# A change to a kernel

A Trainium2 kernel in raw Bass for eight cores. Each change is traced through the code before it is run; then its result is given, and at the end why.

## The inputs

The reference program's inputs, by name, type and shape, before any split over the cores:

~~~text
L0_attn_x: float32 [2, 1024, 128]
L0_attn_W_qkv: float32 [128, 384]
L0_attn_b_qkv: float32 [384]
L0_attn_W_proj: float32 [128, 128]
L0_attn_b_proj: float32 [128]
L0_ffn_gate_w: float32 [128, 16]
L0_ffn_gate_b: float32 [16]
L0_ffn_shared_wg: float32 [128, 64]
L0_ffn_shared_wu: float32 [128, 64]
L0_ffn_shared_wd: float32 [64, 128]
L0_ffn_experts_wg: float32 [16, 128, 64]
L0_ffn_experts_wu: float32 [16, 128, 64]
L0_ffn_experts_wd: float32 [16, 64, 128]
~~~

## The kernel

This version passes the check below. Parts that the changes do not touch are left out, as marked.

~~~python
from contextlib import ExitStack
import numpy as np
from concourse import mybir
F32 = mybir.dt.float32
F32R = mybir.dt.float32r
BF16 = mybir.dt.bfloat16
ALU = mybir.AluOpType
ACT = mybir.ActivationFunctionType
AX_X = mybir.AxisListType.X
CORES = 8
P = 128
B, T, C = 2, 1024, 128
H = 16
DH = C // H
E = 16
I = 64
NCH = E // 2
N = NCH + 1
EPS = 1e-5
SHARING = CORES // B
OWN = T // SHARING
NT = T // P
NI = OWN // P
SLAB = 512
NS = T // SLAB
TPS = SLAB // P
BANK = 512
# ... lines 28 to 39 stand in the diff
def slopes():
    start = 2.0 ** (-(2.0 ** -(np.log2(H) - 3)))
    return np.array([start * start ** i for i in range(H)], np.float32)
# ... lines 43 to 51 left out
def key_columns(core):
    pos = order_of(core)
    at = np.concatenate([pos[:SLAB], pos[:OWN], pos[SLAB:]])
# ... lines 55 to 57 left out
def key_column(p, s, i):
    if p == 1:
        return AGAIN + OWN + s * P
    return (AGAIN if s < NI and i == 0 else 0) + s * P
def positions(core):
    sl = slopes().astype(np.float64)
    pos = order_of(core)
    first = pos[:OWN].min()
# ... lines 66 to 82 stand in the diff
    d = np.abs(np.arange(P)[:, None] - np.arange(P)[None, :])
    table = -0.5 * sl[None, :, None] * d[:, None, :]
    sel = np.zeros((SEL, NCH, 2, I), bf)
# ... lines 86 to 93 left out
EARLY = {"identity": P, "gate_w": E, "gate_b": E}
# ... lines 95 to 97 left out
def lay_out(w):
    early = {"identity": np.eye(P, dtype=np.float32), "gate_w": w["gate_w"], "gate_b": np.tile(w["gate_b"], (P, 1))}
    late = {
        "w_q": w["W_qkv"][:, :C], "w_k": w["W_qkv"][:, C:2 * C], "w_v": w["W_qkv"][:, 2 * C:], "w_proj": w["W_proj"],
        "b_q": np.tile(w["b_qkv"][:C], (P, 1)), "b_k": w["b_qkv"][C:2 * C].reshape(C, 1),
        "b_v": np.tile(w["b_qkv"][2 * C:], (P, 1)), "b_proj": np.tile(w["b_proj"], (P, 1)),
# ... lines 104 to 114 left out
def columns(array, widths):
    views, at = [], 0
# ... lines 117 to 125 left out
DEPTH2 = 4
RING = 4
HID = 3
# ... lines 129 to 137 stand in the diff
    with ExitStack() as ctx:
        def sem(name):
            return ctx.enter_context(nc.semaphore(name))
        def sb(name, cols, dt=F32):
            return ctx.enter_context(nc.sbuf_tensor(name, [P, cols], dt))[:, :]
# ... lines 143 to 146 left out
        ident, gate_w, gate_b = columns(early, EARLY)
# ... lines 148 to 167 left out
        silu = [silu_all[:, k * SLAB:(k + 1) * SLAB] for k in range(HID)]
        hid = [hid_all[:, k * SLAB:(k + 1) * SLAB] for k in range(HID)]
        gated = [sb(f"gated{k}", SLAB) for k in range(2)]
        hid_parts = [[sb(f"hidden_{k}{c}", SLAB, F32R) for c in range(RING)] for k in ("high", "low")]
# ... lines 172 to 191 stand in the diff
        recip = sb("recip", NI * NG * GH).rearrange("p (g i j) -> p g i j", g=NG, i=NI)
        junk = silu_all[:, 0:2 * SLAB].rearrange("p (n t) -> p n t", n=2)
        y_sb = gated[0].rearrange("p (n t) -> p n t", n=2)
        y_first = hid_all[:, 0:NG * NI * GH * DV].rearrange("p (g i j k) -> p g i j k", g=NG, i=NI, j=GH)
# ... lines 196 to 200 left out
        ps = ctx.enter_context(nc.psum_tensor("psum", [P, 8 * BANK], F32))
        bank = [ps[:, b * BANK:(b + 1) * BANK] for b in range(8)]
        gate_ps, up_ps, wt_ps, aux_ps, shared_ps, out_ps = bank[0:2], bank[2:4], bank[4], bank[5], bank[6], bank[7]
        tile_ps, score_ps, acc_ps = bank[0:2], bank[2:4], (bank[4], bank[7])
        yt_ps, mx_ps = aux_ps[:, 0:NI * GH * JW], bank[6][:, 0:OWN]
# ... lines 206 to 208 left out
        early_s, late_s, select_s, ident_bf_s = sem("early"), sem("late"), sem("select"), sem("identity_bf_in")
        raw_s = [sem(f"raw_weights_{k}") for k in range(4)]
        rows_init_s, zeros_s = sem("rows_init"), sem("zeros")
# ... lines 212 to 216 left out
        v_zeros_s, v_more_zeros_s, v_ones_s = sem("v_zeros"), sem("v_more_zeros"), sem("v_ones")
        class Norm:
            def __init__(self, nth, nth_low, tile, tiles, bank_, turned, turned_low, loaded=None):
                self.nth, self.nth_low, self.tile, self.tiles, self.loaded = nth, nth_low, tile, tiles, loaded
                cols = slice(tiles.start * P, tiles.stop * P)
# ... lines 222 to 226 left out
        class Ffn:
            def __init__(self, name, ns, width, norms):
# ... lines 229 to 231 left out
                (self.logits_s, self.z_s, self.tanh_s, self.link_s, self.chosen_s, self.split_s, self.parts_s,
                 self.wt_ps_s, self.wt_s, self.gate_s, self.silu_s, self.up_s, self.gated_s, self.w_s, self.hid_s,
                 self.high_s, self.low_s, self.down_s, self.sum_s, self.turned_s, self.half_s, self.x_s) = (
                    sem(f"{name}_{k}") for k in (
# ... lines 236 to 240 left out
        norm1 = [Norm(s, s, s * TPS, tiles_of(s), (aux_ps, out_ps)[s], xT[0], xT[1], x_in_s[s]) for s in range(NS)]
        norm2 = [Norm(NS + s, None, NT + s * TPS, tiles_of(s), aux_ps, xT2, None) for s in range(NS)]
        norm3 = Norm(2 * NS, NS, 2 * NT, range(NI), aux_ps, xT[0], xT[1])
# ... lines 244 to 257 stand in the diff
        x_bias_s, proj_turned_s, proj_yt_s, proj_s, x_proj_s = (
            sem("x_bias"), sem("proj_turned"), sem("proj_yT"), sem("proj"), sem("x_proj"))
        store_s = sem("store")
        def piece(raw, w, at, size, rows=P):
            return raw, w[0][0:rows, at:at + size], w[1][0:rows, at:at + size]
        PIECES = [piece(raw_gu[:, 0:GU_FIRST], w_gu, 0, GU_FIRST), piece(raw_sd, w_dn, NCH * C, C, I),
                  piece(raw_dn, w_dn, 0, NCH * C), piece(raw_gu[:, GU_FIRST:], w_gu, GU_FIRST, GU - GU_FIRST)]
# ... lines 265 to 272 stand in the diff
            return up_ps[e % 2] if F is ffn1 else bank[e % DEPTH2][:, OWN:2 * OWN]
        def weights_of(F, e):
            return wt_ps if F is ffn1 else (wt_ps, aux_ps)[e % 2][:, 0:OWN]
# ... lines 276 to 289 left out
        def split_hidden(eng, F, n, done):
            rows = rows_of(n % N)
            eng.wait_ge(F.high_s, n + 1)
            eng.tensor_tensor(hid_parts[1][n % RING][rows, 0:F.width], hid[n % HID][rows, 0:F.width],
                              hid_parts[0][n % RING][rows, 0:F.width].bitcast(F32), ALU.subtract).then_inc(done, 1)
        with nc.Block() as block:
            @block.sync
            def _(sp):
                def load_decay(g):
                    at = g % DECAYS * GH
# ... lines 300 to 318 stand in the diff
                sp.dma_start(raw_gu[:, 0:GU_FIRST], d["gate_up"][:, 0:GU_FIRST]).then_inc(raw_s[0], 16)
                sp.dma_start(ident_bf, d["identity_bf"]).then_inc(ident_bf_s, 16)
                sp.dma_start(select[0:SEL], d["select"]).then_inc(select_s, 16)
                sp.dma_start(raw_sd, d["shared_down"]).then_inc(raw_s[1], 16)
                sp.dma_start(raw_dn, d["down"]).then_inc(raw_s[2], 16)
                sp.dma_start(raw_gu[:, GU_FIRST:], d["gate_up"][:, GU_FIRST:]).then_inc(raw_s[3], 16)
# ... lines 325 to 331 stand in the diff
                    load_decay(g)
                for g in range(NG):
                    load_group(0, g)
                for g in range(NG):
                    load_group(1, g)
                    if g < DECAYS:
                        sp.wait_ge(tile_free_s, (g + 1) * SLABS_TILES)
# ... lines 339 to 343 left out
            def _(pool):
# ... lines 345 to 360 left out
                def split_query():
                    q = q_all.rearrange("p (t c) -> p t c", c=COPIES)
                    pool.wait_ge(q_full_s, 1)
                    pool.wait_ge(rows_init_s, 32)
                    pool.tensor_copy(q[:, :, 0:3:2].bitcast(F32R),
                                     q_full.unsqueeze(2).to_broadcast([P, OWN, 2])).then_inc(q_high_s, 1)
                    pool.wait_ge(q_high_s, 1)
# ... lines 368 to 382 stand in the diff
                    pool.tensor_copy(high.bitcast(F32R), tops).then_inc(top_link_s, 1)
                    pool.wait_ge(top_link_s, G + 1)
                    pool.tensor_tensor(low, tops, high, ALU.subtract).then_inc(top_parts_s, 1)
# ... lines 386 to 396 stand in the diff
                    pool.memset(decay_all[:, n * quarter:(n + 1) * quarter], 0.0).then_inc(zeros_s, 1)
                def scale_first(g):
# ... lines 399 to 413 left out
                                   ALU.subtract).then_inc(gate_low_s, 1)
                inverse_deviation(norm1[1])
# ... lines 416 to 422 stand in the diff
                for n in range(NS * N - 1):
                    if n == 12:
                        inverse_deviation(norm2[0])
                        minus_mean(0)
                    split_hidden(pool, ffn1, n, ffn1.low_s)
                    if n == 4:
                        pool.wait_ge(v_zeros_s, 1)
                        pool.wait_ge(v_more_zeros_s, 1)
                        pool.memset(v_heads[:, :, :, DH:DV], 1.0).then_inc(v_ones_s, 1)
                    if n == 5:
                        pool.wait_ge(late_s, 16)
                        pool.tensor_scalar(b_q, b_q, SCALE, None, ALU.mult)
                        pool.tensor_scalar(w_q, w_q, SCALE, None, ALU.mult).then_inc(scaled_q_s, 1)
                    if n == 15:
# ... lines 437 to 462 stand in the diff
                        delta(G + 1 - NG)
                inverse_deviation(norm3)
                for n in range(N - 1):
                    split_hidden(pool, ffn2, n, ffn2.low_s)
            @block.scalar
            def _(act):
# ... lines 469 to 475 left out
                def normalise(s):
                    L = norm2[s]
# ... lines 478 to 489 left out
                def silu_of(F, n):
                    s, c = divmod(n, N)
                    rows = rows_of(c)
# ... lines 493 to 500 left out
                def hidden_high(F, n):
                    rows = rows_of(n % N)
# ... lines 503 to 505 left out
                    act.activation(hid_parts[0][n % RING][rows, 0:F.width], hid[n % HID][rows, 0:F.width],
                                   ACT.Copy).then_inc(F.high_s, 1)
                def sum_out(F, s):
                    act.wait_ge(F.down_s, (s + 1) * N)
                    if s > 0:
                        act.wait_ge(F.turned_s, s)
                    act.activation(out_sb[:, 0:F.width], out_ps[:, 0:F.width], ACT.Copy).then_inc(F.sum_s, 1)
                def keys_high(s):
                    act.wait_ge(k_ps_s, s + 1)
                    if s > 0:
# ... lines 516 to 535 stand in the diff
                        act.wait_ge(y_turned_s, G - 1)
                    act.activation(y_sb[:, G % 2], acc_ps[G % 2][:, 0:OWN], ACT.Copy).then_inc(y_s, 1)
                def factors(g):
                    act.wait_ge(delta_s, g + 1)
                    b = slice(g * SLABS_TILES, (g + 1) * SLABS_TILES)
                    act.activation(factor[:, b], factor[:, b], ACT.Exp).then_inc(factor_s, 1)
# ... lines 542 to 556 left out
                for n in range(NS * N):
# ... lines 558 to 565 left out
                    if n == 14:
                        turned(norm2[0])
# ... lines 568 to 575 stand in the diff
                maxima(0)
                keys_high(1)
# ... lines 578 to 586 stand in the diff
                sums(LAST - 1)
                act.activation(small[:, 1:2], small[:, 0:1], ACT.Silu)
                act.wait_ge(proj_turned_s, 1)
                act.activation(yT, gate_ps[0][:, 0:OWN], ACT.Copy).then_inc(proj_yt_s, 1)
# ... lines 591 to 601 left out
            def _(dve):
                def moments(L):
                    tile_stats(L)
                    mean_var(L)
                def tile_stats(L):
                    if L.loaded is not None:
                        dve.wait_ge(L.loaded, 16)
                    for n in L.tiles:
                        ins = dve.bn_stats(stats[:, 6 * n:6 * (n + 1)], x[:, n])
                    ins.then_inc(stats_s, 1)
                def mean_var(L):
                    dve.wait_ge(stats_s, L.nth + 1)
                    for n in L.tiles:
                        ins = dve.bn_aggr(mv[:, n], stats[:, 6 * n:6 * (n + 1)])
# ... lines 616 to 631 left out
                def route(F, s):
# ... lines 633 to 636 left out
                    for n in range(t.start, t.stop):
                        ins = dve.max(top8[:, n], sig[:, n, 0:E])
# ... lines 639 to 657 left out
                def hidden_of(F, n):
                    s, c = divmod(n, N)
                    rows, e = rows_of(c), n - s - 1
                    to = hid[n % HID][rows, 0:F.width]
# ... lines 662 to 679 left out
                def update(F, s):
                    dve.wait_ge(F.half_s, s + 1)
                    dve.wait_ge(F.turned_s, s + 1)
                    t = F.tiles[s]
                    dve.tensor_tensor(x[:, t], shared_ps[:, 0:F.width].rearrange("p (n c) -> p n c", n=F.tps), x[:, t],
                                      ALU.add).then_inc(F.x_s, 1)
                def keys_low(s):
                    high, low = k_parts
                    dve.wait_ge(k_high_s, s + 1)
                    dve.scalar_tensor_tensor(low, aux_ps, b_k, high, ALU.add,
                                             ALU.subtract).then_inc(k_low_s, 1)
                def query():
                    dve.wait_ge(q_ps_s, 1)
                    dve.wait_ge(scaled_q_s, 1)
# ... lines 694 to 703 stand in the diff
                    dve.tensor_tensor(
                        v_heads[:, s * TPS:(s + 1) * TPS, :, 0:DH],
                        aux_ps.rearrange("p (t h k) -> p t h k", t=TPS, h=H),
                        b_v.rearrange("p (h k) -> p h k", h=H).unsqueeze(1).to_broadcast([P, TPS, H, DH]),
                        ALU.add).then_inc(v_done_s, 1)
                def tile(b):
                    G, r = divmod(b, SLABS_TILES)
                    p, g = divmod(G, NG)
                    j, i = divmod(r, NI)
                    dve.wait_ge(tile_s, b + 1)
                    if p == 1:
                        dve.tensor_reduce(top[:, b:b + 1], tile_ps[b % 2], AX_X, ALU.max).then_inc(tile_free_s, 1)
                        return
                    if r == 0:
                        dve.wait_ge(decay_s[g % DECAYS], 16 * (g // DECAYS + 1))
                    if b >= 2:
                        dve.wait_ge(tile_free_s, b - 1)
# ... lines 721 to 731 stand in the diff
                    turned_ = yt_ps.rearrange("p (i j k) -> p i j k", i=NI, j=GH)[:, :, :, 0:DV]
                    if p == 0:
# ... lines 734 to 736 left out
                    dve.tensor_tensor(y_both[:, g % 2], turned_, y_first[:, g], ALU.add).then_inc(y_read_s, 1)
                    dve.wait_ge(y_read_s, G + 1)
                    dve.reciprocal(recip[:, g], y_both[:, g % 2, :, :, DH]).then_inc(recip_s, 1)
                    dve.wait_ge(recip_s, g + 1)
                    dve.tensor_tensor(
# ... lines 742 to 748 stand in the diff
                for L in norm1:
                    normalise(L)
# ... lines 751 to 761 left out
                for n in range(NS * N):
# ... lines 763 to 768 left out
                    if n == 11:
                        update(ffn1, 0)
                        dve.wait_ge(ffn1.x_s, 1)
                        moments(norm2[0])
                    if n == 15:
# ... lines 774 to 795 stand in the diff
                        dve.tensor_tensor(xs, xs, b_proj.unsqueeze(1).to_broadcast([P, NI, C]),
                                          ALU.add).then_inc(x_bias_s, 1)
                for G in range(LAST - 3, LAST):
# ... lines 799 to 801 left out
                dve.tensor_tensor(x[:, 0:NI], gate_ps[1][:, 0:OWN].rearrange("p (n c) -> p n c", n=NI), x[:, 0:NI],
                                  ALU.add).then_inc(x_proj_s, 1)
# ... lines 804 to 821 left out
            def _(pe):
                def turn(L):
                    for k, n in enumerate(L.tiles):
                        pe.wait_ge(xn_s, L.tile + k + 1)
                        ins = pe.transpose(L.ps[:, k * P:(k + 1) * P], x_n[:, n], ident)
                    ins.then_inc(xn_ps_s, 1)
                def logits(F, s):
                    pe.wait_ge(xt_low_s, F.norms[s].nth_low + 1)
                    to = logits_of(F, s)
                    for k in range(F.tps):
                        cols = slice((s * F.tps + k) * P, (s * F.tps + k + 1) * P)
                        pe.matmul(to[:, k].rearrange("p w e -> p (w e)"), xT[0][:, cols], w_gate, start=True,
                                  stop=False, skip_group_check=True)
                        ins = pe.matmul(to[:, k, 0], xT[1][:, cols], w_gate[:, 0:E], start=False, stop=True,
                                        skip_group_check=True)
                    ins.then_inc(F.logits_s, 1)
                def turn_weights(F, s):
# ... lines 839 to 841 left out
                    for n in range(F.tiles[s].start, F.tiles[s].stop):
                        ins = pe.transpose(aux_ps[0:3 * E].bitcast(BF16)[:, n * P:(n + 1) * P],
                                           wts_parts[:, n].rearrange("p k e -> p (k e)"), ident_bf)
                    ins.then_inc(F.wt_ps_s, 1)
                def product(F, out, at, s):
                    for k, (a, b) in enumerate(PARTS2):
                        ins = pe.matmul(out, w_gu[a][:, at:at + P], xT[b][:, F.cols[s]], start=(k == 0), stop=(k == 2))
# ... lines 849 to 887 left out
                def down(F, n):
# ... lines 889 to 895 left out
                    for k, (a, b) in enumerate(PARTS2):
# ... lines 897 to 900 left out
                        ins = pe.matmul(out_ps[:, 0:F.width], w_dn[a][rows, at:at + C],
# ... lines 902 to 904 left out
                def turn_sum(F, s):
# ... lines 906 to 911 left out
                    for k in range(F.tps):
                        ins = pe.transpose(shared_ps[:, k * P:(k + 1) * P], out_sb[:, k * P:(k + 1) * P], ident)
                    ins.then_inc(F.turned_s, 1)
                def keep_clock(bank_, times):
                    for _ in range(times):
                        pe.matmul(bank_, w_gu[0][:, 0:P], xT[0][:, T - SLAB:], start=True, stop=True)
# ... lines 918 to 937 left out
                def keys(s):
                    pe.matmul(aux_ps, w_k, xT2[:, s * SLAB:(s + 1) * SLAB], start=True, stop=True).then_inc(k_ps_s, 1)
                def query():
                    for i in range(NI):
                        ins = pe.matmul(shared_ps[:, i * P:(i + 1) * P], xT2[:, i * P:(i + 1) * P], w_q,
# ... lines 943 to 956 stand in the diff
                        ins = pe.matmul(aux_ps[:, n * P:(n + 1) * P], xT2[:, at:at + P], w_v, start=True, stop=True)
                    ins.then_inc(v_s, 1)
                def before(n):
                    if n == 11:
                        turn_sum(ffn1, 0)
                    if n == 14:
                        pe.wait_ge(ffn1.wt_s, NS)
                        turn(norm2[0])
# ... lines 965 to 973 stand in the diff
                        keys(0)
                        pe.wait_ge(ffn1.x_s, 1)
                        query()
                def tile(b):
                    G, r = divmod(b, SLABS_TILES)
                    p, g = divmod(G, NG)
# ... lines 980 to 1024 stand in the diff
                    p, g = divmod(G, NG)
                    if w == 0:
                        pe.wait_ge(v_done_s, 1)
                        pe.wait_ge(ffn1.hid_s, NS * N)
                    if G == 1 and s == 0:
                        pe.wait_ge(ffn1.sum_s, NS)
                    if p == 1 and g == 0 and s == 0:
                        pe.wait_ge(v_done_s, 2)
                    if p == 0 and s < NI:
                        pe.wait_ge(decayed_s, g * NI + s + 1)
                    else:
                        pe.wait_ge(exp_s, exps_of(w))
# ... lines 1037 to 1044 stand in the diff
                    pe.wait_ge(y_s, G + 1)
                    if G == 0:
                        pe.wait_ge(v_done_s, NS)
                    else:
                        pe.wait_ge(y_read_s, G)
                    for i in range(NI):
                        ins = pe.transpose(yt_ps[:, i * P:(i + 1) * P], y_sb[:, G % 2, i * P:(i + 1) * P], ident)
                    ins.then_inc(y_turned_s, 1)
# ... lines 1053 to 1064 left out
                pe.wait_ge(ident_bf_s, 16)
                pe.wait_ge(select_s, 16)
                gate_up(ffn1, 2)
# ... lines 1068 to 1109 stand in the diff
                keep_clock(score_ps[1], 4)
                pe.wait_ge(y_out_s, NG)
                for i in range(NI):
                    ins = pe.transpose(gate_ps[0][:, i * P:(i + 1) * P], y[:, i], ident)
                ins.then_inc(proj_turned_s, 1)
                pe.wait_ge(proj_yt_s, 1)
                for i in range(NI):
                    ins = pe.matmul(gate_ps[1][:, i * P:(i + 1) * P], yT[:, i * P:(i + 1) * P], w_proj,
# ... lines 1118 to 1145 left out
    for core in range(CORES):
# ... lines 1147 to 1153 left out
    for core in range(CORES):
        out[core // SHARING, order_of(core)[:OWN]] = r.results[core]["out_0_dram"]
    return out
~~~

## The check

Each version is built for the chip and then run in the instruction-level simulator with its race detector on. The run must end, and the outputs must be finite and agree with the reference within bounds. A version can fail by a data race, a semaphore race, a deadlock, NaN or inf, wrong values, a read of memory that it has not written, or a refusal by the build. The simulator fills memory that was never written with NaN and refuses most reads of bytes that still belong to an earlier tile.

## Change 1, to the kernel above

~~~diff
--- before.py
+++ after.py
@@ -28,12 +28,14 @@
 GH = 4
 NG = H // GH
 JW = 32
-VW = JW
+VW = 16
 DV = DH + 1
+VT = H * VW + JW - VW
 COPIES = 4
 STAGED = 2
 FIXED = COPIES - 1
 KEYS = T + OWN
+RAW = T + SLAB
 AGAIN = SLAB
 SEL = 96
 SCALE = float(DH) ** -0.5
@@ -66,17 +68,18 @@
     at, block = key_columns(core)
     mine = pos[block * P] // P
     coef = (at // P < mine) + 0.5 * (at // P == mine)
-    k_fixed = np.zeros((GH, DH, KEYS), np.float32)
+    staged = np.concatenate([np.arange(SLAB + OWN), np.arange(T, RAW)])
+    k_fixed = np.zeros((GH, DH, RAW), np.float32)
     k_fixed[:, 0:2] = -1
-    k_fixed[:, 2:4] = coef * (at - first)
-    k_fixed[:, 4:6] = coef
+    k_fixed[:, 2:4, staged] = coef * (at - first)
+    k_fixed[:, 4:6, staged] = coef
     since = (pos[:OWN] - first).reshape(NI, P).T
     q_all = np.zeros((P, NI, H, DH, COPIES), np.float32)
     for n, part in enumerate(two_parts(sl)):
         q_all[:, :, :, 2 + n, FIXED] = part
     for n, part in enumerate(two_parts(-sl * since[:, :, None])):
         q_all[:, :, :, 4 + n, FIXED] = part
-    return {"q_all": q_all.reshape(P, -1), "k_fixed": k_fixed.reshape(GH * DH, KEYS)}
+    return {"q_all": q_all.reshape(P, -1), "k_fixed": k_fixed.reshape(GH * DH, RAW)}
 def tables():
     bf = mybir.dt.np(BF16)
     sl = slopes().astype(np.float64)
@@ -129,9 +132,8 @@
 SLABS_TILES = GH * NI
 PAIR = 2
 UNITS = GH * TPS // PAIR
-LEAD = 13
-PV_LAG = 2
-SLOTS = 3
+LEAD = 16
+SLOTS = 4
 DECAYS = 2
 LAST = NS * NG
 def build_program(nc, d, x_in, x_out):
@@ -172,20 +174,21 @@
         out_sb = sb("out_sum", SLAB)
         xT2 = sb("xT2", T)
         k_parts = [sb(f"keys_{k}", SLAB) for k in ("high", "low")]
-        raw_rows = sb("raw_rows", STAGED * KEYS).rearrange("p (g t) -> p g t", g=STAGED)
+        raw_rows = sb("raw_rows", STAGED * RAW).rearrange("p (g t) -> p g t", g=STAGED)
         k_rows = sb("k_rows", NG * KEYS, F32R).rearrange("p (g t) -> p g t", g=NG)
         q_full = sb("q_full", OWN)
         q_all = sb("q_all", OWN * COPIES)
         q_blocks = q_all.rearrange("p (i g r) -> p i g r", i=NI, g=NG)
-        q_plain = sb("q_plain", NG * OWN, F32R).rearrange("p (g t) -> p g t", g=NG)
-        q_less_top = [sb(f"q_less_top{k}", OWN, F32R) for k in range(2)]
-        v = sb("v", NT * H * VW)
-        v_heads = v.rearrange("p (t h k) -> p t h k", t=NT, h=H)
+        q_heads = sb("q_heads", NG * GH * OWN, F32R).rearrange("p (g j t) -> p g j t", g=NG, j=GH)
+        q_turned = sb("q_turned", NG * OWN).rearrange("p (g t) -> p g t", g=NG)
+        v = sb("v", NT * VT)
+        v_tiles = v.rearrange("p (t k) -> p t k", t=NT)
+        v_heads = v_tiles[:, :, 0:H * VW].rearrange("p t (h k) -> p t h k", h=H)
         decay_all = sb("decay", DECAYS * GH * (P + SLAB))
         decay = decay_all.rearrange("p (h t) -> p h t", h=DECAYS * GH)
         decay_exp = sb("decay_exp", H * P).rearrange("p (h t) -> p h t", h=H)
-        probs_all = sb("probs", SLOTS * GH * PAIR * OWN)
-        probs = probs_all.rearrange("p (w j s t) -> p w j s t", w=SLOTS, j=GH, s=PAIR)
+        probs_all = sb("probs", SLOTS * GH * OWN)
+        probs = probs_all.rearrange("p (w j t) -> p w j t", w=SLOTS, j=GH)
         top = sb("top", LAST * SLABS_TILES)
         factor = sb("factor", NG * SLABS_TILES)
         y_both = sb("y_both", 2 * NI * GH * DV).rearrange("p (g i j k) -> p g i j k", g=2, i=NI, j=GH)
@@ -244,14 +247,15 @@
         ffn1, ffn2 = Ffn("ffn1", NS, SLAB, norm1), Ffn("ffn2", 1, OWN, [norm3])
         k_ps_s, k_high_s, k_low_s = sem("keys_psum"), sem("keys_high"), sem("keys_low")
         q_ps_s, q_full_s, q_high_s, q_low_s = sem("q_psum"), sem("q_done"), sem("q_high"), sem("q_low")
-        q_turned_s, q_plain_s = sem("q_turned"), [sem(f"q_plain_{k}") for k in range(2)]
+        q_zeros_s, q_turned_s, q_copied_s = sem("q_zeros"), sem("q_turned"), sem("q_copied")
+        first_act_s, first_dve_s, q_heads_s = sem("first_heads_act"), sem("first_heads_dve"), sem("q_heads")
         v_s, v_done_s = sem("v_psum"), sem("v_sbuf")
         shift_link_s, shift_s, scaled_q_s = sem("shift_link"), sem("shift"), sem("q_weights_scaled")
         rows_s = [[sem(f"rows_{s}_{g}") for g in range(NG)] for s in range(NS)]
         rows_done_s = [sem(f"rows_rounded_{s}") for s in range(NS)]
         tile_s, tile_free_s, merged_s = sem("tile"), sem("tile_free"), sem("merged")
         top_link_s, top_parts_s = sem("top_link"), sem("top_parts_done")
-        top_turned_s, top_rows_s = sem("top_turned"), sem("top_rows")
+        top_turned_s, top_copied_s, top_rows_s = sem("top_turned"), sem("top_copied"), sem("top_rows")
         score_s, exp_s, decayed_s, pv_s = sem("scores"), sem("exp"), sem("decayed"), sem("pv")
         y_s, y_turned_s, y_read_s, scaled_s = sem("y"), sem("y_turned"), sem("y_read"), sem("y_scaled")
         delta_s, factor_s, recip_s, y_out_s = sem("delta"), sem("factor_exp"), sem("recip_done"), sem("y_out")
@@ -265,8 +269,7 @@
         def rows_of_head(j):
             return slice(j * JW, (j + 1) * JW)
         def exps_of(w):
-            G, s = divmod(w, TPS)
-            return G * UNITS + (s // PAIR + 1) * GH
+            return PAIR * (w + 1)
         def gate_of(F, e):
             return gate_ps[e % 2] if F is ffn1 else bank[e % DEPTH2][:, 0:OWN]
         def up_of(F, e):
@@ -300,19 +303,18 @@
                     sp.dma_start(decay[:, at:at + GH, 2 * P:3 * P],
                                  d["decay"].rearrange("p (h t) -> p h t", h=H)[:, g * GH:(g + 1) * GH]
                                  ).then_inc(decay_s[g % DECAYS], 16)
-                def load_rows(s, g, copy, part, to, start, size):
-                    rows = raw_rows[copy::COPIES, g % STAGED, to:to + size]
-                    source = k_parts[part][g * JW:(g + 1) * JW, start:start + size]
-                    sp.dma_start(rows, source).then_inc(rows_s[s][g], 16)
+                def load_rows(s, g, copy, part):
+                    times = 2 if s == 0 else 1
+                    rows = raw_rows[copy::COPIES, g % STAGED, s * T:s * T + times * SLAB]
+                    source = k_parts[part][g * JW:(g + 1) * JW].unsqueeze(1).to_broadcast([JW, times, SLAB])
+                    sp.dma_start(rows.rearrange("p (n t) -> p n t", n=times), source).then_inc(rows_s[s][g], 16)
                 def load_group(s, g):
                     if g >= STAGED:
                         sp.wait_ge(rows_done_s[s], g - STAGED + 1)
                     for copy in range(FIXED):
                         part = 0 if copy < 2 else 1
                         sp.wait_ge((k_high_s, k_low_s)[part], s + 1)
-                        load_rows(s, g, copy, part, 0 if s == 0 else AGAIN + OWN, 0, SLAB)
-                        if s == 0:
-                            load_rows(s, g, copy, part, AGAIN, 0, OWN)
+                        load_rows(s, g, copy, part)
                 sp.dma_start(x[:, 0:TPS], x_in[:, 0:TPS]).then_inc(x_in_s[0], 16)
                 sp.dma_start(early, d["early"]).then_inc(early_s, 16)
                 sp.dma_start(x[:, TPS:], x_in[:, TPS:]).then_inc(x_in_s[1], 16)
@@ -325,7 +327,7 @@
                 sp.dma_start(late, d["late"]).then_inc(late_s, 16)
                 sp.dma_start(q_all, d["q_all"]).then_inc(rows_init_s, 16)
                 sp.dma_start(raw_rows[FIXED::COPIES],
-                             d["k_fixed"].unsqueeze(1).to_broadcast([GH * DH, STAGED, KEYS])).then_inc(rows_init_s, 16)
+                             d["k_fixed"].unsqueeze(1).to_broadcast([GH * DH, STAGED, RAW])).then_inc(rows_init_s, 16)
                 sp.dma_start(decay_exp, d["decay_exp"].rearrange("p (h t) -> p h t", h=H)).then_inc(decay_exp_s, 16)
                 sp.wait_ge(zeros_s, 4)
                 for g in range(DECAYS):
@@ -368,15 +370,27 @@
                     pool.tensor_tensor(q[:, :, 1], q_full, q[:, :, 0], ALU.subtract).then_inc(q_low_s, 1)
                 def round_rows(s, g):
                     cols = slice(0, SLAB + OWN) if s == 0 else slice(SLAB + OWN, KEYS)
+                    size = cols.stop - cols.start
                     pool.wait_ge(rows_init_s, 32)
-                    pool.wait_ge(rows_s[s][g], 16 * FIXED * (2 if s == 0 else 1))
-                    pool.tensor_copy(k_rows[:, g, cols], raw_rows[:, g % STAGED, cols]).then_inc(rows_done_s[s], 1)
+                    pool.wait_ge(rows_s[s][g], 16 * FIXED)
+                    pool.tensor_copy(k_rows[:, g, cols],
+                                     raw_rows[:, g % STAGED, s * T:s * T + size]).then_inc(rows_done_s[s], 1)
+                def heads_of(g, done):
+                    for j in range(GH):
+                        rows = rows_of_head(j)
+                        pool.tensor_copy(q_heads[rows, g, j], q_turned[rows, g]).then_inc(done, 1)
+                def plain_heads(g):
+                    pool.wait_ge(q_copied_s, g)
+                    heads_of(g, q_heads_s)
+                def heads_less_top(G):
+                    pool.wait_ge(top_copied_s, G + 1)
+                    heads_of(G % NG, top_rows_s)
                 def split_maxima(G):
                     p, g = divmod(G, NG)
                     if p == 0:
                         pool.wait_ge(tile_free_s, (G + 1) * SLABS_TILES)
                     else:
-                        pool.wait_ge(merged_s, 2 * (G - NG) + 2)
+                        pool.wait_ge(merged_s, G - NG + 1)
                     heads = q_blocks[:, :, g].rearrange("p i (j r) -> p i j r", j=GH)
                     high, low = heads[:, :, :, FIXED], heads[:, :, :, COPIES + FIXED]
                     tops = top[:, G * SLABS_TILES:(G + 1) * SLABS_TILES].rearrange("p (j i) -> p i j", j=GH)
@@ -386,11 +400,11 @@
                 def own_tile(g, s):
                     w = g * TPS + s
                     pool.wait_ge(exp_s, exps_of(w))
-                    block_ = probs[:, w // PAIR % SLOTS, :, s, s * P:(s + 1) * P]
+                    block_ = probs[:, w % SLOTS, :, s * P:(s + 1) * P]
                     pool.tensor_tensor(block_, block_, decay_exp[:, g * GH:(g + 1) * GH], ALU.mult).then_inc(decayed_s, 1)
                 def delta(g):
                     b0, b1 = (slice(n * SLABS_TILES, (n + 1) * SLABS_TILES) for n in (g, NG + g))
-                    pool.wait_ge(merged_s, 2 * g + 2)
+                    pool.wait_ge(merged_s, g + 1)
                     pool.tensor_tensor(factor[:, b0], top[:, b0], top[:, b1], ALU.subtract).then_inc(delta_s, 1)
                 def zeros(n):
                     quarter = DECAYS * GH * (P + SLAB) // 4
@@ -416,7 +430,7 @@
                 weights_low(0)
                 weights_low(1)
                 zeros(3)
-                half = NT * H * VW // 2
+                half = NT * VT // 2
                 pool.memset(v[:, half:], 0.0).then_inc(v_more_zeros_s, 1)
                 split_weights(pool, ffn1, 0)
                 weights_low(2)
@@ -437,26 +451,36 @@
                         split_query()
                     if n == 4:
                         split_weights(pool, ffn1, 1)
+                    if n in (6, 7, 8, 9):
+                        pool.memset(q_heads[:, n - 6].bitcast(F32), 0.0).then_inc(q_zeros_s, 1)
+                pool.wait_ge(q_zeros_s, NG)
                 round_rows(0, 0)
                 round_rows(0, 1)
+                plain_heads(1)
                 inverse_deviation(norm2[1])
                 minus_mean(1)
+                round_rows(0, 2)
+                plain_heads(2)
                 pool.wait_ge(decay_exp_s, 16)
-                round_rows(0, 2)
                 split_maxima(0)
+                heads_less_top(0)
+                plain_heads(3)
                 for G in range(LAST):
                     p, g = divmod(G, NG)
                     if p == 0:
                         own_tile(g, 0)
+                    if G + 1 < LAST:
+                        split_maxima(G + 1)
+                    if p == 0:
                         own_tile(g, 1)
+                    if G + 1 < LAST:
+                        heads_less_top(G + 1)
                     if G == 0:
                         round_rows(0, 3)
                     elif G < NG:
                         round_rows(1, G - 1)
                     elif G == NG:
                         round_rows(1, NG - 1)
-                    if G + 1 < LAST:
-                        split_maxima(G + 1)
                     if p == 1:
                         scale_first(g)
                     if G + 1 >= NG and G + 1 < LAST:
@@ -516,20 +540,32 @@
                         for g in range(NG):
                             act.wait_ge(rows_s[0][g], 16 * FIXED * 2)
                     act.activation(k_parts[0].bitcast(F32R), aux_ps, ACT.Identity, bias=b_k).then_inc(k_high_s, 1)
-                def plain_query(half):
-                    act.wait_ge(q_turned_s, half + 1)
-                    act.activation(q_plain[:, 2 * half:2 * half + 2], gate_ps[half].rearrange("p (g t) -> p g t", g=2),
-                                   ACT.Copy).then_inc(q_plain_s[half], 1)
+                def first_heads():
+                    act.wait_ge(q_zeros_s, NG)
+                    act.wait_ge(q_turned_s, 1)
+                    for j in range(2):
+                        rows = rows_of_head(j)
+                        act.activation(q_heads[rows, 0, j], score_ps[0][rows, 0:OWN], ACT.Copy).then_inc(first_act_s, 1)
+                def query_out(g):
+                    act.wait_ge(q_turned_s, g // 2 + 1)
+                    act.activation(q_turned[:, g], score_ps[g // 2][:, g % 2 * OWN:(g % 2 + 1) * OWN],
+                                   ACT.Copy).then_inc(q_copied_s, 1)
                 def maxima(G):
                     act.wait_ge(top_turned_s, G + 1)
-                    act.activation(q_less_top[G % 2], mx_ps, ACT.Copy).then_inc(top_rows_s, 1)
+                    if G == 0:
+                        act.wait_ge(q_heads_s, 2 * GH)
+                    elif G < NG:
+                        act.wait_ge(q_heads_s, G * GH)
+                    else:
+                        act.wait_ge(top_rows_s, (G - NG + 1) * GH)
+                    act.activation(q_turned[:, G % NG], mx_ps, ACT.Copy).then_inc(top_copied_s, 1)
                 def exp(u):
-                    w, j = divmod(u, GH)
+                    w, pair = divmod(u, PAIR)
                     if w >= SLOTS:
-                        act.wait_ge(pv_s, PAIR * (w - SLOTS + 1))
+                        act.wait_ge(pv_s, w - SLOTS + 1)
                     act.wait_ge(score_s, u + 1)
-                    act.activation(probs[:, w % SLOTS, j],
-                                   score_ps[u % 2].rearrange("p (s t) -> p s t", s=PAIR), ACT.Exp).then_inc(exp_s, 1)
+                    act.activation(probs[:, w % SLOTS, 2 * pair:2 * pair + 2],
+                                   score_ps[u % 2].rearrange("p (j t) -> p j t", j=2), ACT.Exp).then_inc(exp_s, 1)
                 def sums(G):
                     act.wait_ge(pv_s, (G + 1) * TPS)
                     if G >= 2:
@@ -568,8 +604,11 @@
                     hidden_high(ffn1, n)
                     if n == 14:
                         keys_high(0)
-                plain_query(0)
+                first_heads()
+                query_out(1)
                 sum_out(ffn1, 1)
+                query_out(2)
+                query_out(3)
                 act.activation(small[:, 1:2], small[:, 0:1], ACT.Exp)
                 normalise(1)
                 turned(norm2[1])
@@ -578,9 +617,9 @@
                 for G in range(LAST):
                     for k in range(UNITS):
                         exp(G * UNITS + k)
-                        if k == 3 and G > 0:
+                        if k == 4 and G > 0:
                             sums(G - 1)
-                        if k == 6 and G + 1 < LAST:
+                        if k == 5 and G + 1 < LAST:
                             maxima(G + 1)
                         if k == 1 and G >= NG:
                             factors(G - NG)
@@ -694,10 +733,12 @@
                     dve.tensor_tensor(q_full.rearrange("p (i c) -> p i c", i=NI),
                                       shared_ps[:, 0:OWN].rearrange("p (i c) -> p i c", i=NI),
                                       b_q.unsqueeze(1).to_broadcast([P, NI, C]), ALU.add).then_inc(q_full_s, 1)
-                def plain_query(half):
-                    dve.wait_ge(q_turned_s, half + 1)
-                    dve.tensor_copy(q_plain[:, 2 * half:2 * half + 2], gate_ps[half].rearrange("p (g t) -> p g t", g=2)
-                                    ).then_inc(q_plain_s[half], 1)
+                def first_heads():
+                    dve.wait_ge(q_zeros_s, NG)
+                    dve.wait_ge(first_act_s, 2)
+                    for j in range(2, GH):
+                        rows = rows_of_head(j)
+                        dve.tensor_copy(q_heads[rows, 0, j], score_ps[0][rows, 0:OWN]).then_inc(first_dve_s, 1)
                 def values(s):
                     dve.wait_ge(v_s, s + 1)
                     dve.wait_ge(v_ones_s, 1)
@@ -721,11 +762,11 @@
                     table = decay[:, g % DECAYS * GH + j, i * P:i * P + SLAB]
                     dve.tensor_tensor_reduce(junk[:, b % 2], tile_ps[b % 2], table, 1.0, -3.0e38, ALU.add, ALU.max,
                                              top[:, b:b + 1]).then_inc(tile_free_s, 1)
-                def merge(hh):
-                    half = SLABS_TILES // 2
-                    b0, b1 = slice((hh - 2 * NG) * half, (hh - 2 * NG + 1) * half), slice(hh * half, (hh + 1) * half)
+                def merge(G):
+                    b0, b1 = (slice(n * SLABS_TILES, (n + 1) * SLABS_TILES) for n in (G - NG, G))
                     dve.wait_ge(tile_free_s, b1.stop)
-                    dve.tensor_tensor(top[:, b1], top[:, b1], top[:, b0], ALU.max).then_inc(merged_s, 1)
+                    dve.scalar_tensor_tensor(top[:, b1], top[:, b1], 0.0, top[:, b0],
+                                             ALU.max, ALU.add).then_inc(merged_s, 1)
                 def sums_of(G):
                     p, g = divmod(G, NG)
                     dve.wait_ge(y_turned_s, G + 1)
@@ -742,7 +783,7 @@
                         y[:, :, g * GH * DH:(g + 1) * GH * DH].rearrange("p i (j k) -> p i j k", j=GH),
                         y_both[:, g % 2, :, :, 0:DH], recip[:, g].unsqueeze(3).to_broadcast([P, NI, GH, DH]),
                         ALU.mult).then_inc(y_out_s, 1)
-                dve.memset(v[:, 0:NT * H * VW // 2], 0.0).then_inc(v_zeros_s, 1)
+                dve.memset(v[:, 0:NT * VT // 2], 0.0).then_inc(v_zeros_s, 1)
                 dve.memset(wT, 0.0).then_inc(wt_zero_s, 1)
                 for L in norm1:
                     moments(L)
@@ -774,22 +815,24 @@
                         keys_low(0)
                         query()
                 split_hidden(dve, ffn1, NS * N - 1, last_hidden_low_s)
-                dve.wait_ge(late_s, 16)
-                values(0)
-                plain_query(1)
-                update(ffn1, 1)
-                dve.wait_ge(ffn1.x_s, 2)
-                moments(norm2[1])
+                first_heads()
                 for b in range(LAST * SLABS_TILES):
                     tile(b)
-                    if b == 7:
+                    if b == 1:
+                        dve.wait_ge(late_s, 16)
+                        values(0)
+                    if b == 3:
+                        update(ffn1, 1)
+                        dve.wait_ge(ffn1.x_s, 2)
+                        moments(norm2[1])
+                    if b == 11:
                         keys_low(1)
-                    if b == 14:
+                    if b == 16:
                         values(1)
                     G, r = divmod(b, SLABS_TILES)
-                    if G >= NG and (r + 1) % (SLABS_TILES // 2) == 0:
-                        merge(2 * G + r // (SLABS_TILES // 2))
-                    if r == 4 and G >= 3:
+                    if G >= NG and r == SLABS_TILES - 1:
+                        merge(G)
+                    if r == SLABS_TILES - 1 and G >= 3:
                         sums_of(G - 3)
                     if b == NG * SLABS_TILES + 2:
                         xs = x[:, 0:NI]
@@ -943,14 +986,17 @@
                                         start=True, stop=True)
                     ins.then_inc(q_ps_s, 1)
                 def turn_query(n):
-                    if n == NS * N - 1:
+                    if n == NS * N - 2:
                         pe.wait_ge(q_low_s, 1)
-                        pe.wait_ge(ffn1.silu_s, NS * N)
+                        pe.wait_ge(ffn1.gated_s, NS * NCH)
                         for half in range(2):
                             for k in range(2 * NI):
                                 g, i = 2 * half + k // NI, k % NI
-                                ins = pe.transpose(gate_ps[half][:, k * P:(k + 1) * P], q_blocks[:, i, g], ident)
+                                ins = pe.transpose(score_ps[half][:, k * P:(k + 1) * P], q_blocks[:, i, g], ident)
                             ins.then_inc(q_turned_s, 1)
+                    else:
+                        pe.wait_ge(k_low_s, 1)
+                        values(0)
                 def values(s):
                     for n in range(TPS):
                         at = (s * TPS + n) * P
@@ -965,9 +1011,6 @@
                 def beside(n):
                     if n == 6:
                         turn_weights(ffn1, 1)
-                    if n == 17:
-                        pe.wait_ge(k_low_s, 1)
-                        values(0)
                     if n == 14:
                         pe.wait_ge(scaled_q_s, 1)
                         pe.wait_ge(xt_s, norm2[0].nth + 1)
@@ -980,45 +1023,50 @@
                     j, i = divmod(r, NI)
                     if r == 0:
                         pe.wait_ge(rows_done_s[p], g + 1)
-                    if b < 2:
-                        pe.wait_ge(q_plain_s[0], 1)
-                        pe.wait_ge(q_plain_s[1], 1)
-                    else:
+                    if b == 0:
+                        pe.wait_ge(ffn1.silu_s, NS * N)
+                    if b < 2 * NI:
+                        pe.wait_ge(first_act_s, j + 1)
+                    elif G == 0:
+                        pe.wait_ge(first_dve_s, j - 1)
+                    elif p == 0:
+                        pe.wait_ge(q_heads_s, (g - 1) * GH + j + 1)
+                    if b >= 2:
                         pe.wait_ge(tile_free_s, b - 1)
                     at = key_column(1, 0, i) if p == 1 else OWN if i == 0 else 0
-                    pe.matmul(tile_ps[b % 2], q_plain[rows_of_head(j), g, i * P:(i + 1) * P],
-                              k_rows[rows_of_head(j), g, at:at + SLAB], start=True, stop=True).then_inc(tile_s, 1)
+                    pe.matmul(tile_ps[b % 2], q_heads[:, g, j, i * P:(i + 1) * P],
+                              k_rows[:, g, at:at + SLAB], start=True, stop=True).then_inc(tile_s, 1)
                 def turn_maxima(G):
                     if G == 0:
                         pe.wait_ge(ffn1.x_s, NS)
                     else:
-                        pe.wait_ge(top_rows_s, G)
+                        pe.wait_ge(top_copied_s, G)
                     pe.wait_ge(top_parts_s, G + 1)
                     for i in range(NI):
                         ins = pe.transpose(mx_ps[:, i * P:(i + 1) * P], q_blocks[:, i, G % NG], ident)
                     ins.then_inc(top_turned_s, 1)
                 def scores(u):
-                    w, j = divmod(u, GH)
-                    G, pair = divmod(w, TPS // PAIR)
+                    w, pair = divmod(u, PAIR)
+                    G, s = divmod(w, TPS)
                     p, g = divmod(G, NG)
-                    rows = rows_of_head(j)
-                    if u < 2:
-                        pe.wait_ge(ffn1.gated_s, NS * NCH)
+                    heads = slice(2 * pair, 2 * pair + 2)
+                    if u == 0:
+                        pe.wait_ge(first_dve_s, 2)
+                        pe.wait_ge(q_copied_s, NG - 1)
+                    elif u >= 2:
+                        pe.wait_ge(exp_s, u - 1)
+                    if s == 0:
+                        pe.wait_ge(top_rows_s, G * GH + 2 * pair + 2)
+                    if p == 0 and s < NI:
+                        to = score_ps[u % 2].rearrange("p (j t) -> p j t", j=2)
+                        for i in range(NI):
+                            at, cols = key_column(p, s, i), slice(i * P, (i + 1) * P)
+                            ins = pe.matmul(to[:, :, cols], k_rows[:, g, at:at + P], q_heads[:, g, heads, cols],
+                                            start=True, stop=True)
                     else:
-                        pe.wait_ge(exp_s, u - 1)
-                    if u % UNITS == 0:
-                        pe.wait_ge(top_rows_s, G + 1)
-                    for k in range(PAIR):
-                        s = PAIR * pair + k
-                        to = score_ps[u % 2][:, k * OWN:(k + 1) * OWN]
-                        if p == 0 and s < NI:
-                            for i in range(NI):
-                                at = key_column(p, s, i)
-                                ins = pe.matmul(to[:, i * P:(i + 1) * P], k_rows[rows, g, at:at + P],
-                                                q_less_top[G % 2][rows, i * P:(i + 1) * P], start=True, stop=True)
-                        else:
-                            at = key_column(p, s, 0)
-                            ins = pe.matmul(to, k_rows[rows, g, at:at + P], q_less_top[G % 2][rows], start=True, stop=True)
+                        at = key_column(p, s, 0)
+                        ins = pe.matmul(score_ps[u % 2], k_rows[:, g, at:at + P],
+                                        q_heads[:, g, heads].rearrange("p j t -> p (j t)"), start=True, stop=True)
                     ins.then_inc(score_s, 1)
                 def pv(w):
                     G, s = divmod(w, TPS)
@@ -1037,8 +1085,9 @@
                     if s == 0 and G >= 2:
                         pe.wait_ge(y_s, G - 1)
                     for j in range(GH):
-                        ins = pe.matmul(acc_ps[G % 2][j * JW:(j + 1) * JW, 0:OWN], v_heads[:, p * TPS + s, g * GH + j],
-                                        probs[:, w // PAIR % SLOTS, j, s % PAIR], start=(s == 0), stop=(s == TPS - 1),
+                        at = (g * GH + j) * VW
+                        ins = pe.matmul(acc_ps[G % 2][j * JW:(j + 1) * JW, 0:OWN], v_tiles[:, p * TPS + s, at:at + JW],
+                                        probs[:, w % SLOTS, j], start=(s == 0), stop=(s == TPS - 1),
                                         skip_group_check=True)
                     ins.then_inc(pv_s, 1)
                 def turn_sums(G):
@@ -1068,42 +1117,42 @@
                 pe.wait_ge(ffn1.z_s, NS)
                 turn_weights(ffn1, 0)
                 chunks(ffn1, before, beside, turn_query)
+                pe.wait_ge(ffn1.hid_s, NS * N)
+                tile(0)
+                tile(1)
                 turn_sum(ffn1, 1)
-                pe.wait_ge(ffn1.gated_s, NS * NCH)
-                keep_clock(score_ps[1], 2)
-                for b in range(6):
+                for b in range(2, 9):
                     tile(b)
-                    if b > 0:
-                        keep_clock(acc_ps[1], 1)
+                    keep_clock(acc_ps[0], 1)
                 pe.wait_ge(v_done_s, 1)
                 turn(norm2[1])
-                tile(6)
-                tile(7)
-                keep_clock(acc_ps[1], 1)
+                tile(9)
                 pe.wait_ge(xt_s, norm2[1].nth + 1)
                 keys(1)
-                tile(8)
                 turn_maxima(0)
-                tile(9)
-                done = 10
+                for b in range(10, 13):
+                    tile(b)
+                    keep_clock(acc_ps[0], 1)
+                done = 13
                 for G in range(LAST):
                     for k in range(UNITS):
                         u = G * UNITS + k
                         scores(u)
-                        ahead = min(u + LEAD + 1, 10 + 3 * u // 2, LAST * SLABS_TILES)
+                        ahead = min(u + LEAD + 1, 14 + 3 * u // 2, LAST * SLABS_TILES)
                         for b in range(done, ahead):
                             tile(b)
                         done = max(done, ahead)
                         if u == 3:
                             pe.wait_ge(k_low_s, NS)
                             values(1)
-                        if k % 2 == 1 and u // 2 >= PV_LAG:
-                            pv(u // 2 - PV_LAG)
-                        if k == 6 and G + 1 < LAST:
+                        if k % 4 == 3 and u > 3:
+                            pv(u // 2 - 3)
+                            pv(u // 2 - 2)
+                        if k == 4 and G + 1 < LAST:
                             turn_maxima(G + 1)
-                        if k == 5 and G > 0:
+                        if k == 6 and G > 0:
                             turn_sums(G - 1)
-                for w in range(LAST * TPS - PV_LAG, LAST * TPS):
+                for w in range(LAST * TPS - 2, LAST * TPS):
                     pv(w)
                 turn_sums(LAST - 1)
                 pe.wait_ge(exp_s, LAST * UNITS)
~~~

### Trace

1. The hunks, in order.
- Constants: VW 32 to 16, VT = 16*16+32-16 = 272, RAW = 1024+512 = 1536, LEAD 16, SLOTS 4, PV_LAG removed.
- `positions`: k_fixed becomes RAW wide, filled through `staged`.
- Buffers: raw_rows, q_heads, q_turned, v/v_tiles/v_heads, probs. q_plain and q_less_top go.
- Semaphores: q_zeros, q_copied, first_heads (two), q_heads and top_copied are new; q_plain goes. `exps_of` changes.
- SP: `load_rows` issues one DMA for each copy, with a broadcast for s=0.
- Pool: `round_rows`, head copies, q_heads zeros, new merge counts, new order.
- ACT: `first_heads`, `query_out`, `maxima`, `exp` by head pairs.
- DVE: `first_heads`, `merge`, new positions for values, update and keys_low.
- PE: query transposes into banks 2 and 3, full-height tile and score matmuls, pv from v_tiles, new schedule.

2. Host arrays and raw_rows. `staged` has 768 + 512 = 1280 entries, and `at` has 512+256+512 = 1280. The s=0 DMA writes columns 0:1024 as two copies of 512; s=1 writes 1024:1536. `round_rows(0,g)` reads 0:768 and `round_rows(1,g)` reads 1024:1536 into k_rows 768:1280. Fixed rows have data at exactly those columns. Shapes and contents agree.

3. Space. Bytes per partition: raw_rows +2048; q_plain 4096 to q_heads 16384, +12288; q_turned +4096; q_less_top -2048; v 16384 to 8704, -7680; probs 24576 to 16384, -8192. The net is +512. The total cannot be formed from the printed lines, and the growth is small.

4. v windows. The last head starts at 15*16 = 240 and its 32 columns end at 272 = VT. Each window takes the next head's 16 columns too; those accumulator rows are dropped by `[:, :, :, 0:DV]`... with DV = 17, does a head need 17 columns of a 16-wide slot? C=128 and H=16 give DH = 8, so DV = 9. It fits. The two memsets cover 0:1088 and 1088:2176 of 8*272 = 2176.

5. Head buffers. Could a copy precede the zeros? Pool issues four memsets at n = 6 to 9 and waits `q_zeros_s, NG`; ACT and DVE wait on the same. Pool's `plain_heads(1..3)` raise q_heads_s to 4, 8, 12. PE tile b=8 (G=1, j=0) waits for 1, and b=31 (G=3, j=3) waits for 12. Consistent.
Could `heads_less_top(0)` overwrite q_heads[:,0] under the tiles? `split_maxima(0)` waits tile_free_s >= 8 earlier on Pool, so those tiles are finished.
`maxima(4)` rewrites q_turned[:,0] after top_rows_s >= 4, the count when `heads_less_top(0)` is complete. Good.

6. Merge. In pass 1 the tiles read heads that already carry minus the first maximum, so max(new,0)+old is the merged maximum. merged_s now rises once for each group, and the waits `G - NG + 1` and `g + 1` match.

7. Bank 2. After `first_heads`, ACT runs `query_out(1)`, whose only wait is q_turned_s >= 1; it reads score_ps[0][:, 256:512]. DVE waits first_act_s >= 2 and reads score_ps[0] on partitions 64:96 and 96:128. Does anything order these two? ACT never waits on first_dve_s there. Both are reads, so no bytes conflict, but the Trainium skill's PSUM page says that ScalarE and VectorE reads of one bank and quadrant at once raise PSUM_COLLISION, reads included. This is a real overlap hazard. Whether the check's detector reports two reads is not settled by the printed lines. It stays open as a possible earlier report.

8. probs ring. exp(8) has w=4 and waits pv_s >= 1; PE issues pv(0) and pv(1) at u=7, and scores(8) waits exp_s >= 7. exp(12) has w=6 and needs pv_s >= 3; pv(2) and pv(3) follow scores(11). At u=63, pv(28) and pv(29) go out, then the tail issues 30 and 31. No cycle. `exps_of(w)` = 2(w+1) matches two exps for each w.

9. Counts on rows_s[0][g]. The only increments are in `load_rows`: `sp.dma_start(...).then_inc(rows_s[s][g], 16)`. Before, for s=0, each copy made two calls, the second being `load_rows(s, g, copy, part, AGAIN, 0, OWN)`: 3 copies * 2 * 16 = 96. Now each copy makes one call: 3 * 16 = 48. The broadcast factor `times` changes the shape, not the increment.
Pool was changed accordingly: `pool.wait_ge(rows_s[s][g], 16 * FIXED)` is 48.
The remaining waiter is ACT's `keys_high`. Under `if s > 0:` it has, as unchanged context, `for g in range(NG): act.wait_ge(rows_s[0][g], 16 * FIXED * 2)`. With `FIXED = COPIES - 1` = 3 that is 96. Can anything raise rows_s[0][0] past 48? `load_group(0, g)` runs once for each g; `load_group(1, g)` raises rows_s[1][g]. Nothing does. The wait is never met.

10. Is `keys_high(1)` reached, and does the stop spread? ACT calls it right after `maxima(0)`. That needs q_heads_s >= 8 and top_turned_s >= 1. Pool reaches plain_heads(2) and `split_maxima(0)` using group 0 tiles and rows with counts of 48; PE does `turn_maxima(0)` after that. So ACT arrives and halts on rows_s[0][0] >= 96.
k_high_s stays at 1. DVE after tile 11 enters `keys_low(1)`, which waits `k_high_s, s + 1` = 2, and stops with tile_free_s at 12.
PE issues tile(12) (needs 11), scores(0), and tile(13) (needs 12). At u=1, ahead = min(18, 15) = 15, so tile(14) waits for 13 and stops. ACT, having never left keys_high(1), issues no exp. Pool stops at `own_tile(0, 0)` waiting exp_s. SP in `load_group(1, 0)` waits k_high_s >= 2. All five streams are stuck, so the run cannot end.

11. PE query transposes. Banks 2 and 3 are also up_ps; the wait `ffn1.gated_s, NS * NCH` covers their readers. The `else` branch runs values(0) for the other calls of `turn_query`; the lines of `chunks` that choose n are left out. scores(0) waits first_dve_s >= 2 and q_copied_s >= 3, so both readers have finished before bank 2 is overwritten.

12. Weighing. The missed wait of 96 against a semaphore that ends at 48 is certain on every schedule. The ACT and DVE reads of bank 2 come earlier in time but are a read with a read, and may be unreported. The forecast is a hang: ACT waits for ever in `keys_high(1)`, with a bank conflict report as the lesser alternative.

Verdict before the run: it deadlocks (chance of passing: 2 in 100).

### Result

The version failed with a data race.

~~~text
PsumBankConflict: PSUM bank conflict (core 0): DVE READ(psum) and the earlier Activation READ(psum) both use PSUM bank 2, partitions 64-95, and nothing orders them: the earlier instruction is Activation instruction #58 and engine DVE is only synchronized with Activation instructions through #57.
Prior Instruction I-550 : ACT Activation wait:S[q_turned]>=1 out=[dt.float32@q_turned_set+256:[[1024, 128], [1, 256]]] in=[dt.float32@psum_set+1280:[[4096, 128], [1, 256]], 0, 1, 0] func=ActivationFunctionType.Copy  update:S[q_copied]++1
Current Instruction I-1108 : DVE TensorCopy wait:S[first_heads_act]>=2 out=[dt.float32r@q_heads_set+262656:[[4096, 32], [1, 256]]] in=[dt.float32@psum_set+263168:[[4096, 32], [1, 256]]]  update:S[first_heads_dve]++1
~~~

## Trying a fix

Step 7 found it: ACT I-550, `query_out(1)`, reads `psum_set+1280` after `q_turned>=1`, and DVE I-1108 reads partitions 64-95 after `first_heads_act>=2`. ACT must wait for both DVE copies. Steps 9 and 10 found the second fault, `keys_high` waiting for 96.

~~~diff
--- before.py
+++ after.py
@@ -539,5 +539,5 @@
                     if s > 0:
                         for g in range(NG):
-                            act.wait_ge(rows_s[0][g], 16 * FIXED * 2)
+                            act.wait_ge(rows_s[0][g], 16 * FIXED)
                     act.activation(k_parts[0].bitcast(F32R), aux_ps, ACT.Identity, bias=b_k).then_inc(k_high_s, 1)
                 def first_heads():
@@ -606,4 +606,5 @@
                         keys_high(0)
                 first_heads()
+                act.wait_ge(first_dve_s, GH - 2)
                 query_out(1)
                 sum_out(ffn1, 1)
~~~

`first_dve_s` reaches 2 when both DVE reads of bank 2 are complete, and DVE's `first_heads` waits for `q_zeros_s`, which ACT's `first_heads` has already passed, and for the two ACT copies already issued, so the new wait closes no cycle. The count of 48 equals three increments of 16, so `keys_high(1)` can proceed once all first-slab loads have landed. Groups 2 and 3 load after the first two `round_rows`, which precede it. The remaining risk is a later conflict, a values error or a fault in the left-out schedule lines that the early stop hid. Chance of passing: 77 in 100.

The patched version failed with a data race.

~~~text
RaceCondition: Serialization hazard (Pool instruction with Q7 core 2 reading SBUF partitions 32-47 then Pool instruction with Q7 core 0 reading SBUF partitions 32-47): the earlier instruction is Pool instruction #64 and engine Pool is only synchronized with Pool instructions through #61 when the current instruction issues; two Q7 cores both reading, or both writing, the same 16 SBUF partitions at the same time can corrupt data and hang the Pool engine (seen on trn2 hardware). Make the Pool engine wait for the earlier instruction's completion before it issues the current one.
Earlier instruction:
I-234 :  PL TensorCopy wait:S[rows_0_1]>=48 out=[dt.float32r@k_rows_set+1280:[[5120, 128], [1, 768]]] in=[dt.float32@raw_rows_set+1536:[[3072, 128], [1, 768]]]  update:S[rows_rounded_0]++1
Current instruction:
[cut]
~~~

### A second try, on top of the first

The first patch held as far as this run shows: the bank 2 report is gone, and a Pool hazard that it hid now shows. The current instruction is cut. Earlier I-234 is `round_rows(0, 1)`, 128 partitions high, so Q7 core 2 serves 32-47. Next comes `plain_heads(1)`; its copy for j=1 starts at partition 32, so core 0 serves 32-47. `q_copied_s` does not cover I-234; Pool is synchronized only through #61, not #64. Change 1 added these copies in `heads_of` without fences. Entry needs completion of the last full-height Pool instruction: `rows_done_s[0]` for plain heads, `top_parts_s` and `decayed_s` for the others. Exit needs the copies' own counts, since `inverse_deviation`, `round_rows` or `split_maxima` can follow. Waiting in both callers mends every instance.

~~~diff
--- before.py
+++ after.py
@@ -382,8 +382,14 @@
                 def plain_heads(g):
                     pool.wait_ge(q_copied_s, g)
+                    pool.wait_ge(rows_done_s[0], min(g + 1, NG - 1))
                     heads_of(g, q_heads_s)
+                    pool.wait_ge(q_heads_s, g * GH)
                 def heads_less_top(G):
                     pool.wait_ge(top_copied_s, G + 1)
+                    pool.wait_ge(top_parts_s, G + 1)
+                    if G > 0:
+                        pool.wait_ge(decayed_s, NI * min(G, NG))
                     heads_of(G % NG, top_rows_s)
+                    pool.wait_ge(top_rows_s, (G + 1) * GH)
                 def split_maxima(G):
                     p, g = divmod(G, NG)
~~~

Every head copy now starts after the last full-height Pool instruction has completed, and none follows before the copies complete. Each new wait counts only Pool increments issued earlier: rows 2, 3 and 3; `top_parts_s` 1 to 8; `decayed_s` 2 to 8; `q_heads_s` 4 to 12; `top_rows_s` 4 to 32. So no wait can close a cycle. The four copies within a call touch separate partitions. Another hidden conflict later in the attention loop, or wrong values, remains possible. Chance of passing: 77 in 100.

The patched version passed the check.

The run confirms the patched program under the check, not on a chip. It cures both reported faults, and gives up overlap between ACT's `query_out(1)` and the DVE copies, and between Pool head copies and their neighbours. The new `top_parts_s` wait repeats order that `top_copied_s` already carries. "ACT must wait for both DVE copies" is too strong: DVE could have waited for `query_out(1)` instead. No run tested the 48 count alone.

## Why change 1 failed

Two engines may not use one PSUM bank and 32-partition quadrant at once, reads against reads and disjoint columns included; the Trainium skill's PSUM page gives the rule. Before the change, the two halves of `plain_query` read `gate_ps[0]` and `gate_ps[1]`, which are different banks. After it, ACT's `query_out(1)` and DVE's `first_heads` both read `score_ps[0]`, with partitions 64 to 127 in common and no wait between them.

The second rule is Pool's: the Q7 cores are counted from the operand's start partition, so two starts can give the same 16 partitions to different cores. The lines that `heads_of` replaced were safe: the query copies ran as whole-height copies on ACT and DVE, and no Pool copy in the printed lines started at a head's partition.

A chip would be harmed where the PSUM reads overlap: that page measured ScalarE against VectorE reads raising `PSUM_COLLISION` on every execute, mostly with wrong data. The Pool hazard is real on trn2 too.

The trace in hindsight. The forecast went wrong in steps 7 and 12. Step 7 found the exact pair and named the rule, then added "Whether the check's detector reports two reads is not settled by the printed lines". Step 12 ranked it below the hang because it "may be unreported". That assumption rested on nothing: the page it cited counts such reads as a collision, and the check's race detector asks for an ordering. Step 12 itself placed the reads earlier in time than the hang.

Step 5 wrote "Consistent" of the counts and "Good" of the overwrites of the head buffers, and both hold. It did not ask which Q7 core serves each partition in the new copies, so the Pool hazard was missed.

Steps 9 and 10 hold on recount: three increments of 16 make 48, and `16 * FIXED * 2` asks for 96. The hang was not run in isolation. The patched version does not have it: its wait is `16 * FIXED`.

To carry over. When a change moves an engine's PSUM access to a bank that another engine also uses, look for waits that order the two per bank and 32-partition quadrant, directly or through other engines, and treat missing order as a conflict even if both only read disjoint columns.
